# A change to a kernel

A Trainium2 kernel in Tile. Each change is traced through the code before it is run; then its result is given, and at the end why.

## The inputs

From the reference program:

~~~python
kernel_name = 'mk_pixart_seq_d1_seqx_r4_5fe24f'
~~~

The reference program's inputs, by name, type and shape:

~~~text
x: float32 [16, 256, 256]
cond_1024: float32 [16, 256]
ctx_1024: float32 [16, 256, 256]
L0_xcond_W_mod: float32 [256, 1536]
L0_xcond_b_mod: float32 [1536]
L0_xcond_W_qkv: float32 [256, 768]
L0_xcond_b_qkv: float32 [768]
L0_xcond_W_proj: float32 [256, 256]
L0_xcond_b_proj: float32 [256]
L0_xcond_W_qc: float32 [256, 256]
L0_xcond_b_qc: float32 [256]
L0_xcond_W_kvc: float32 [256, 512]
L0_xcond_b_kvc: float32 [512]
L0_xcond_W_cproj: float32 [256, 256]
L0_xcond_b_cproj: float32 [256]
L0_xcond_W_mlp1: float32 [256, 1024]
L0_xcond_b_mlp1: float32 [1024]
L0_xcond_W_mlp2: float32 [1024, 256]
L0_xcond_b_mlp2: float32 [256]
~~~

## The kernel

This version passes the check below. Parts that the changes do not touch are left out, as marked.

~~~python
from collections import defaultdict
from itertools import islice, zip_longest
from contextlib import ExitStack
import concourse.bass as bass
import concourse.tile as tile
from concourse import mybir
from concourse.masks import make_identity
from concourse._compat import with_exitstack
F32 = mybir.dt.float32
F32R = mybir.dt.float32r
AF = mybir.ActivationFunctionType
ALU = mybir.AluOpType
AX = mybir.AxisListType
P = 128
EPS = 1e-6
@with_exitstack
def pixart_block(
    ctx: ExitStack,
    tc: tile.TileContext,
    x, cond, ctxt,
    W_mod, b_mod, W_qkv, W_proj, b_proj, W_qc, W_kvc,
    W_cproj, b_cproj, W_mlp1, W_mlp2, b_mlp2, bias_rows,
    out,
):
    nc = tc.nc
    B, N, H = x.shape
    NH = 16
    HD = H // NH
    SCALE = HD ** -0.5
    NT = N // P
    KC = H // P
    MLP = W_mlp1.shape[1]
    NF = MLP // P
    class InOrder:
        def __init__(self, eng, on):
            self.eng, self.on = eng, on
        def __getattr__(self, op):
            f = getattr(self.eng, op)
            def issue(*a, **k):
                i = f(*a, **k)
                return tc.keep_in_program_order(i) if self.on else i
            return issue
    E_ = {'M': ((-17, -12, -10, -1, 1), (0, 3, 4, 7, 9), (8, 11, 13, 15)), 'CUT': 8, 'LN': {'s': 'pool', 'c': 'pool', 'q': 'pool'}, 'ON': (1, 1, 1), 'L0': -16, 'L1': 1, 'S0': -7, 'A0': 0, 'T0': 1, 'H': (7, 11, 14, 15), 'S1': 5, 'A1': 7, 'L2': 9, 'T1': 9, 'S2': 32, 'AP': 23, 'DV': (0, 1), 'HP': (0, 0), 'BZ': {}, 'AV': {1: [(1, 2), (1, 3)], 9: [(0, 0), (0, 1)]}, 'AHEAD': (0, 0, 0, 0, 0, 2), 'W1P': [(-9, 1), (-8, 1), (-7, 1), (-6, 1), (-5, 1), (-5, 5), (-4, 1), (-4, 3), (-4, 5), (-3, 1), (-3, 3), (-3, 5), (-2, 1)], 'W2P': [(-4, 7), (-3, 0), (-3, 4), (-3, 6), (-3, 7), (-2, 2), (-2, 4), (-2, 6), (-1, 0), (-1, 1)], 'XP': 1, 'IL': 1, 'MF': 0, 'SH': 4, 'RAMP': 1, 'HA': 1, 'MP': 16, 'W': (7, 1, 0, 0), 'PRE': 'z0qp z0kp load silu b10 turn L0a L0b brow scale sc1 hik L0d shift T0t lok T0h T0l bk hiq loq K0a K0b K0x0 K0x1 K0y0p K0y1p bq K0l Q0a K0l0 K0l1 Q0b L1a L1b Q0x0 Q0y0p Q0x1 Q0y1p Q0l Q0l0 Q0l1 L1d T1t T1h hiv T1l K1a K1b lov z1k z1q K1x0 K1x1 Q1a K1l Q1b K1l0 K1l1 Q1x0 Q1x1 ld2 Q1l Q1l0 Q1l1 V0a V0b one0 z2kp z2qp vone ld3', 'SL': {(-1, 0): 'one1 one2', (-1, 1): 'ld4', (-1, 2): 'bv', (-1, 5): 'rest', (-1, 7): 'rest', (0, 0): 'rest', (0, 1): 'rest', (0, 2): 'rest', (0, 4): 'rest', (0, 5): 'rest', (0, 6): 'rest', (1, 1): 'rest', (1, 3): 'rest'}}
    PE = InOrder(nc.tensor, True)
    ACT, DVE, POOL, SP = (InOrder(e, True) for e in (nc.scalar, nc.vector, nc.gpsimd, nc.sync))
    const = ctx.enter_context(tc.tile_pool(name="const", bufs=1))
    work = ctx.enter_context(tc.tile_pool(name="work", bufs=2))
    dram = ctx.enter_context(tc.tile_pool(name="dram", bufs=2, space=bass.MemoryType.DRAM))
    psum = ctx.enter_context(tc.tile_pool(name="psum", bufs=2, space=bass.MemoryType.PSUM))
    LONG, SHORT = "gen", "tr"
    ps_turn = [0]
    def ps_gen(name, tag=None):
        if tag is None and ps_turn[0] is not None:
            ps_turn[0] ^= 1
            tag = (SHORT, LONG)[ps_turn[0]]
        tag = tag or SHORT
        return psum.tile([P, 512], F32, tag=tag, name=name, bufs=2)
    wz = const.tile([P, P], F32, name="wz")
    DVE.memset(wz, 0.0)
    ident = const.tile([P, P], F32, name="ident")
    make_identity(nc, ident)
    mhalf = const.tile([P, 2], F32, name="mhalf")
    POOL.memset(mhalf, -0.5)
    big = [const.tile([P, 2, 8, N], F32R, name=f"big{i}") for i in range(3)]
    vts = [const.tile([P, NT, NH, 32], F32, name=f"v{i}") for i in range(3)]
    wself = const.tile([P, 16, H], F32R, name="wself")
    ones = const.tile([8, N], F32, name="ones")
    DVE.memset(ones, 1.0)
    BMOD, BQKV, BQC, BKVC, BM1 = 0, 12, 18, 20, 24
    ct_ = work.tile([B, 2, H], F32, tag="qkh", name="c_sb", bufs=3)
    c_sb, th = ct_[:, 0], ct_[:, 1]
    SP.dma_start(c_sb, cond)
    X = {}
    def tok(ap, b):
        return ap[b].rearrange("(t p) h -> p t h", p=P)
    def load_x(b):
        X[b] = work.tile([P, NT, H], F32, tag="x", name=f"x_{b}", bufs=5)
        SP.dma_start(X[b], tok(x, b))
    brow = const.tile([32, P], F32, name="brow")
    def stage(w_ap, c0, name, tag="pt", bufs=5, t=None):
        if t is None:
            t = work.tile([P, KC, H], F32, tag=tag, name=name, bufs=bufs)
        SP.dma_start(t, w_ap[:, c0:c0 + H].rearrange("(k p) c -> p k c", p=P))
        return t
    def split(hi, lo, src, eng=POOL, hp=0):
        (DVE, POOL, ACT)[E_['HP'][hp]].tensor_copy(hi, src) if E_['HP'][hp] < 2 else ACT.copy(hi, src)
        eng.tensor_tensor(lo, src, hi, ALU.subtract)
    def wtile(name, c):
        return [const.tile([P, KC, c], F32R, name=f"{name}{s}") for s in ("h", "l")]
# ... lines 90 to 92 left out
    cpT = const.tile([P, 12, B], F32, name="cpT")
    bqkv = const.tile([P, 6, B], F32, name="bqkv")
    sc1 = const.tile([P, 2, 2, B], F32, name="sc1")
    bT = const.tile([P, 32], F32, name="bT")
    sT = const.tile([P, KC, B], F32, name="sT")
    cb = const.tile([P, H], F32, name="cb")
    gd = dram.tile([B, 4, H], F32, name="gd", bufs=1)
    cd = dram.tile([1, H], F32, name="cd", bufs=1)
    def cols(dst, src, rhs, bias, name):
        pst = ps_gen(f"ps_{name}")
        n = 0
        for w in src:
            for t in range(w.shape[2] // P):
                for k in range(KC):
                    PE.matmul(pst[:, n * B:(n + 1) * B], w[:, k, t * P:(t + 1) * P], rhs[:, k],
                              start=(k == 0), stop=(k == KC - 1))
                n += 1
        DVE.tensor_tensor(dst, pst[:, :n * B].rearrange("p (n b) -> p n b", b=B),
                          bias.unsqueeze(2).to_broadcast([P, n, B]), ALU.add)
    def cols_wide(dst, w, lhs, bias, name):
        row = work.tile([B, H], F32, tag="xg", name=f"row_{name}")
        pst = ps_gen(f"ps_{name}")
        for k in range(KC):
            PE.matmul(pst[:B, :H], lhs[:, k], w[:, k], start=(k == 0), stop=(k == KC - 1))
        ACT.copy(row, pst[:B, :H])
        yield
        pst = ps_gen(f"psc_{name}")
        for n in range(KC):
            PE.transpose(pst[:, n * B:(n + 1) * B], row[:, n * P:(n + 1) * P], ident[:B, :B])
        DVE.tensor_tensor(dst, pst[:, :KC * B].rearrange("p (n b) -> p n b", b=B),
                          bias.unsqueeze(2).to_broadcast([P, KC, B]), ALU.add)
    def busy(n):
        for _ in range(n):
            PE.matmul(st[:, 0, :P], wz, wz, start=True, stop=True)
    st = psum.tile([P, 2, 512], F32, tag="st", name="st", bufs=1)
    ts = [work.tile([P, 2, KC, H], F32, tag="pt", name=f"wf{i}", bufs=5) for i in range(3)]
    wm0, wm1, wk, wq, wv = (ts[i // 2][:, i % 2] for i in range(5))
    dummy = const.tile([P, 2], F32, name="dummy")
    def f_load():
        X[0] = work.tile([P, NT, H], F32, tag="x", name="x_0", bufs=5)
        ACT.dma_start(X[0], tok(x, 0))
        stage(W_mod, H, "", t=wm1)
        SP.dma_start(brow, bias_rows)
        stage(W_qkv, H, "", t=wk)
        stage(W_mod, 0, "", t=wm0)
        stage(W_qkv, 0, "", t=wq)
        load_x(1)
        stage(W_qkv, 2 * H, "", t=wv)
    def f_silu():
        ACT.activation(dummy, mhalf, AF.Tanh)
        ACT.activation(th, c_sb, AF.Tanh, scale=0.5)
        DVE.scalar_tensor_tensor(th, th, 1.0, c_sb, ALU.add, ALU.mult)
    def f_turn():
        pst = ps_gen("ps_silu")
        for k in range(KC):
            PE.transpose(pst[:, k * B:(k + 1) * B], th[:, k * P:(k + 1) * P], ident[:B, :B])
        ACT.mul(sT.rearrange("p k b -> p (k b)"), pst[:, :KC * B], 0.5)
    def f_brow():
        pst = ps_gen("ps_brow")
        PE.transpose(pst[:, :32], brow, ident[:32, :32])
        ACT.copy(bT, pst[:, :32])
    def f_scale():
        cols(cpT[:, 2:4], [wm1], sT, bT[:, BMOD + 2:BMOD + 4], "scale")
    def f_sc1():
        DVE.tensor_scalar(sc1[:, 0], cpT[:, 2:4], 1.0, None, ALU.add)
    def f_shift():
        cols(cpT[:, 0:2], [wm0], sT, bT[:, BMOD:BMOD + 2], "shift")
    def f_b(i):
        w = (wq, wk, wv)[i]
        cols(bqkv[:, 2 * i:2 * i + 2], [w], cpT, bT[:, BQKV + 2 * i:BQKV + 2 * i + 2], "b" + "qkv"[i])
    def f_hi(i):
        ACT.copy((Wq, Wk, Wv)[i][0], (wq, wk, wv)[i])
    def f_lo(i):
        w = (Wq, Wk, Wv)[i]
        (POOL if i < 2 else DVE).tensor_tensor(w[1], (wq, wk, wv)[i], w[0], ALU.subtract)
    def setup_rest():
        gb = work.tile([B, 2, 2, H], F32, tag="pt", name="gb", bufs=5)
        gA, bb = gb[:, 0], gb[:, 1]
        bc = const.tile([1, H], F32, name="bc")
# ... lines 172 to 179 left out
        yield
        pst = ps_gen("ps_ga")
        for k in range(KC):
            PE.matmul(pst[:B, :H], sT[:, k], wg[:, k], start=(k == 0), stop=(k == KC - 1))
        DVE.tensor_tensor(gA[:, 0], pst[:B, :H], bb[:, 0], ALU.add)
        yield
        pst = ps_gen("ps_pb")
        for k in range(KC):
            PE.matmul(pst[:B, :H], bqkv[:, 4 + k], wp[:, k], start=(k == 0), stop=(k == KC - 1))
        DVE.tensor_tensor(gA[:, 1], pst[:B, :H], bb[:, 1], ALU.add)
        DVE.tensor_tensor(gA[:, 1], gA[:, 1], gA[:, 0], ALU.mult)
# ... lines 191 to 200 left out
        pst = ps_gen("ps_cb")
# ... lines 202 to 209 left out
    def layernorm(src, name):
        o = Box()
        def stats():
            o.st = work.tile([P, NT, 6], F32, tag="bnst", name=f"st_{name}")
            for t in range(NT):
                DVE.bn_stats(o.st[:, t], src()[:, t])
        def rstd(power=True):
            o.mv = work.tile([P, NT, 2], F32, tag="bnmv", name=f"mv_{name}")
            for t in range(NT):
                DVE.bn_aggr(o.mv[:, t], o.st[:, t])
            o.rs = work.tile([P, NT], F32, tag="rstd", name=f"rs_{name}")
            DVE.tensor_scalar(o.rs, o.mv[:, :, 1], EPS, None, ALU.add)
            if power:
                o.pow()
        def pow():
            POOL.tensor_tensor(o.rs, o.rs, mhalf, ALU.pow)
        def apply(eng=E_['LN'].get(name[0])):
            o.xn = work.tile([P, NT, H], F32, tag="xn", name=f"xn_{name}", bufs=3)
            if eng == "act":
                nb = work.tile([P, NT], F32, tag="nb", name=f"nb_{name}")
# ... lines 230 to 238 left out
        o.steps, o.pow = [stats, rstd, apply], pow
        return o
    def transposed(src, name, scale=None, pool=False):
        o = Box()
        def turn():
            o.ps = ps_gen(f"psT_{name}", SHORT)
            for f in range(KC):
                for t in range(NT):
                    PE.transpose(o.ps[:, f * N + t * P:f * N + (t + 1) * P],
                                 src()[:, t, f * P:(f + 1) * P], ident)
        def high():
            hi = work.tile([P, KC, N], F32R, tag="xTh", name=f"xTh_{name}", bufs=5)
            lo = work.tile([P, KC, N], F32R, tag="xTl", name=f"xTl_{name}", bufs=5)
            o.xT = (hi, lo)
            if scale is None:
                ACT.copy(hi.rearrange("p k n -> p (k n)"), o.ps)
            else:
                for f in range(KC):
                    ACT.activation(hi[:, f], o.ps[:, f * N:(f + 1) * N], AF.Identity, scale=scale[f])
        def low():
            hi, lo = o.xT
            if scale is None:
                DVE.tensor_tensor(lo.rearrange("p k n -> p (k n)"), o.ps,
                                  hi.rearrange("p k n -> p (k n)"), ALU.subtract)
            else:
                for f in range(KC):
                    DVE.scalar_tensor_tensor(lo[:, f], o.ps[:, f * N:(f + 1) * N], scale[f],
                                             hi[:, f], ALU.mult, ALU.subtract)
        def low_pool():
            hi, lo = o.xT
            y = work.tile([P, KC, N], F32, tag="y", name=f"y_{name}", bufs=2)
            if scale is None:
                ACT.copy(y.rearrange("p k n -> p (k n)"), o.ps)
            else:
                for f in range(KC):
                    ACT.activation(y[:, f], o.ps[:, f * N:(f + 1) * N], AF.Identity, scale=scale[f])
            POOL.tensor_tensor(lo, y, hi, ALU.subtract)
        o.parts = [turn, high, low]
        o.low_pool = low_pool
        o.turn, o.high, o.low = turn, high, low_pool if pool else low
        return o
    def mm3(dst, W, f, xT):
        n = 0
        for k in range(KC):
            for a, b in ((W[0], xT[0]), (W[0], xT[1]), (W[1], xT[0])):
                PE.matmul(dst, a[:, k, f * P:(f + 1) * P], b[:, k],
                          start=(n == 0), stop=(n == 3 * KC - 1))
                n += 1
    def mm3_tok(dst, xT, t, W, kn=KC, start=True, stop=True):
        n = 0
        for k in range(kn):
            for a, b in ((xT[0], W[0]), (xT[0], W[1]), (xT[1], W[0])):
                PE.matmul(dst, a[:, k, t * P:(t + 1) * P], b[:, k],
                          start=(start and n == 0), stop=(stop and n == 3 * kn - 1))
                n += 1
    def lane(o, half):
        rows = slice(half * 64, half * 64 + 64)
        for low in (False, True):
            for f in range(2):
                for k in range(KC):
                    for a, b in (((1, 0),) if low else ((0, 0), (0, 1))):
                        xT, W = o.src.xT, o.W
                        x_, w_ = xT[a][rows, k], W[b][rows, k]
                        if o.tok:
                            x_ = x_[:, f * P:(f + 1) * P]
                        else:
                            w_ = w_[:, f * P:(f + 1) * P]
                        PE.matmul(o.ps[:, f * N:(f + 1) * N], *((x_, w_) if o.tok else (w_, x_)),
                                  start=o.fresh, stop=(half == 1 and low and k == KC - 1),
                                  skip_group_check=True)
                        o.fresh = False
                        yield
    def lanes(x, y):
        if x:
            x.ps, x.fresh = ps_gen(f"ps_{x.name}", LONG), True
        return zip_longest(*(lane(o, half) for half, o in enumerate((x, y)) if o))
    def run(steps, n=12):
        for _ in islice(steps, n):
            pass
    def to_stack(W, src, bias, dst, which, name):
        o = Box()
        lo_row = (2, 1)[which]
        o.W, o.src, o.tok, o.name = W, src, False, name
        def first():
            o.ps = ps_gen(f"ps_{name}")
            mm3(o.ps[:, 0:N], W, 0, src.xT)
        def second():
            mm3(o.ps[:, N:], W, 1, src.xT)
            high()
        def high():
            o.hi = work.tile([P, KC, N], F32R, tag="qkh", name=f"h_{name}", bufs=3)
            for f in range(KC):
                ACT.activation(o.hi[:, f], o.ps[:, f * N:(f + 1) * N], AF.Identity, bias=bias[f])
        def low():
            o.lo = work.tile([P, KC, N], F32R, tag="qkl", name=f"l_{name}", bufs=3)
            for f in range(KC):
                DVE.scalar_tensor_tensor(o.lo[:, f], o.ps[:, f * N:(f + 1) * N], bias[f], o.hi[:, f],
                                         ALU.add, ALU.subtract)
        def low_pool():
            o.lo = work.tile([P, KC, N], F32R, tag="qkl", name=f"l_{name}", bufs=3)
            y = work.tile([P, KC, N], F32, tag="A", name=f"y_{name}", bufs=1)
            for f in range(KC):
                ACT.activation(y[:, f], o.ps[:, f * N:(f + 1) * N], AF.Identity, bias=bias[f])
            POOL.tensor_tensor(o.lo, y, o.hi, ALU.subtract)
        def send(f, part, q=SP):
            row = f * 64 + ((0, 3 - lo_row)[part] if part < 2 else lo_row)
            q.dma_start(dst[row:row + 4 * HD - 3:4].bitcast(F32), (o.hi if part < 2 else o.lo)[:, f].bitcast(F32))
        def send_all():
            for part in range(3):
                for f in range(KC):
                    send(f, part)
        o.send = send
        o.parts = [first, second, low]
        o.low_pool = low_pool
        o.high, o.low = high, low
        o.send_high = lambda: [send(f, part) for part in range(2) for f in range(KC)]
        o.send_low = lambda: [send(f, 2) for f in range(KC)]
        o.steps = [first, second, lambda: (low(), send_all())]
        return o
    def to_v(W, src, vt, name):
        o = Box()
        o.W, o.src, o.tok, o.name = W, src, True, f"v_{name}"
        def first():
            o.ps = ps_gen(f"psv_{name}")
            mm3_tok(o.ps[:, 0:H], src.xT, 0, W)
        def second():
            mm3_tok(o.ps[:, H:], src.xT, 1, W)
            keep()
        def keep():
            ACT.copy(vt[:, :, :, 0:HD], o.ps.rearrange("p (t h i) -> p t h i", t=NT, h=NH))
        o.steps = [first, second]
        o.keep = keep
        return o
    X1 = {}
    G = {}
    X2d = dram.tile([B, N, H], F32, name="x2d", bufs=1)
    def load(u):
        if u.kind == "s":
            load_x(u.b)
        else:
            u.ct = work.tile([P, NT, H], F32, tag="c", name=f"c_{u.b}")
            SP.dma_start(u.ct, tok(ctxt, u.b))
    def bc_t(ap):
        return ap.unsqueeze(1).to_broadcast([P, NT, H])
    def build_pre(u):
        b = u.b
        u.mx = None
        if u.kind == "s":
            ln = layernorm(lambda: X[b], f"s{b}")
            u.ln = [ln]
            T = transposed(lambda: ln.xn, f"s{b}", [sc1[:, 0, f, b:b + 1] for f in range(KC)])
            u.T = [T]
            u.K = to_stack(Wk, T, [bqkv[:, 2 + f, b:b + 1] for f in range(KC)], u.k, 1, f"k{b}")
            u.Q = to_stack(Wq, T, [bqkv[:, f, b:b + 1] for f in range(KC)], u.q, 0, f"q{b}")
            u.V = to_v(Wv, T, u.v, f"s{b}")
        else:
            lc = layernorm(lambda: u.ct, f"c{b}")
            lx = layernorm(lambda: X1[b], f"q{b}")
            u.ln = [lc, lx]
            Tc = transposed(lambda: lc.xn, f"c{b}", pool=True)
            Tx = transposed(lambda: lx.xn, f"q{b}", pool=True)
            u.T = [Tc, Tx]
            u.K = to_stack(Wkc, Tc, [bT[:, BKVC + f:BKVC + f + 1] for f in range(KC)], u.k, 1, f"kc{b}")
            u.Q = to_stack(Wqc, Tx, [bT[:, BQC + f:BQC + f + 1] for f in range(KC)], u.q, 0, f"qc{b}")
            u.V = to_v(Wvc, Tc, u.v, f"c{b}")
    def build_post(u):
        b, name = u.b, f"{u.kind}{u.b}"
        W = Wp if u.kind == "s" else Wcp
        o = Box()
        def begin():
            if u.kind == "c":
                return
            G[b] = work.tile([P, 2, H], F32, tag="g", name=f"g_{b}", bufs=3)
            SP.dma_start(G[b].rearrange("p a h -> p (a h)"),
                         gd[b, 0:2].rearrange("a h -> (a h)").partition_broadcast(P))
        def gate():
            if u.kind == "c":
                return
            o.xg = work.tile([P, NT, H], F32, tag="xg", name=f"xg_{b}")
            POOL.tensor_tensor(o.xg, X[b], bc_t(G[b][:, 1]), ALU.add)
        def turn(hf):
            o.ps = ps_gen(f"psA{hf}_{name}", SHORT)
            for t in range(NT):
                for r in range(2):
                    PE.transpose(o.ps[:, (2 * t + r) * P:(2 * t + r + 1) * P],
                                 u.oT[hf][:, r, t * P:(t + 1) * P], ident)
        def norm(hf):
            if hf == 0:
                o.A = work.tile([P, NT, H], F32, tag="A", name=f"A_{name}", bufs=1)
            pv = o.ps.rearrange("p (x h c) -> p x h c", x=4, h=4)
            rc = work.tile([P, 4, 4, 1], F32, tag="rc", name=f"rc{hf}_{name}")
            DVE.reciprocal(rc, pv[:, :, :, HD:HD + 1])
            A = o.A.rearrange("p t (r f) -> p (t r) f", r=2)[:, :, 64 * hf:64 * hf + 64]
            DVE.tensor_tensor(A.rearrange("p x (h i) -> p x h i", h=4),
                              pv[:, :, :, 0:HD], rc.to_broadcast([P, 4, 4, HD]), ALU.mult)
        aT = transposed(lambda: o.A, f"a{name}", pool=True)
        def proj(t):
            if t == 0:
                o.ps = ps_gen(f"psP_{name}")
            mm3_tok(o.ps[:, t * H:(t + 1) * H], aT.xT, t, W)
        def end():
            t1 = work.tile([P, NT, H], F32, tag="t1", name=f"t1_{name}")
            o.t1 = t1
            ACT.copy(t1.rearrange("p t h -> p (t h)"), o.ps)
        def add():
            t1 = o.t1
            if u.kind == "s":
                POOL.tensor_tensor(t1, t1, bc_t(G[b][:, 0]), ALU.mult)
                X1[b] = work.tile([P, NT, H], F32, tag="x1", name=f"x1_{b}", bufs=5)
                POOL.tensor_tensor(X1[b], o.xg, t1, ALU.add)
            else:
                POOL.tensor_tensor(t1, t1, X1[b], ALU.add)
                o.out = t1
        def store():
            if u.kind == "c":
                SP.dma_start(tok(X2d, b), o.out)
        o.W, o.src, o.tok, o.name = W, aT, True, f"P_{name}"
        o.aT, o.begin, o.gate, o.turn, o.norm, o.proj, o.end, o.add, o.store = aT, begin, gate, turn, norm, proj, end, add, store
        u.post = o
        o.hurry = u.kind == "s" and b in (0, B - 1)
    def heads(g):
        return [(par, 2 * g + j) for j in range(2) for par in range(2)]
    sp = psum.tile([P, 2, 512], F32, tag="s", name="s", bufs=1)
    turn_of_s = [0]
    def s_tile(u, g, par, t, bank=None):
        alone = bank is None
        if alone:
            turn_of_s[0] ^= 1
            bank = turn_of_s[0]
        for j in range(2):
            PE.matmul(sp[:, bank, j * N:(j + 1) * N],
                      u.q[par * 64:par * 64 + 63, 2 * g + j, t * P:(t + 1) * P],
                      u.k[par * 64:par * 64 + 63, 2 * g + j, :], start=True, stop=True)
            if j == 0:
                yield
        if u.mx is None:
            u.mx = work.tile([P, 2, 2, 4, NT], F32, tag="mx", name=f"mx_{u.n}", bufs=3)
        mx = u.mx.rearrange("p f r a t -> p r f a t")
        a = slice(2 * (g % 2), 2 * (g % 2) + 2)
        if alone:
            DVE.tensor_reduce(mx[:, par, g // 2, a, t], sp[:, bank].rearrange("p (j n) -> p j n", j=2),
                              AX.X, ALU.max)
        elif bank == 1:
            DVE.tensor_reduce(mx[:, :, g // 2, a, t], sp.rearrange("p r (j n) -> p r j n", j=2),
                              AX.X, ALU.max)
        yield
    def m_part(u, hf):
        pst = ps_gen(f"psm_{u.n}_{hf}", SHORT)
        PE.transpose(pst[:16, :P], u.mx[:, hf].rearrange("p r a t -> p (r a t)"), ident)
        m = work.tile([16, P], F32R, tag="m", name=f"m_{u.n}_{hf}", bufs=1)
        ACT.mul(m, pst[:16, :P], -1.0)
        for par in range(2):
            SP.dma_start(u.q[par * 64 + 63:par * 64 + 64, 4 * hf:4 * hf + 4, :].bitcast(F32),
                         m[par * 8:(par + 1) * 8].bitcast(F32))
    def t_part(u, pair, par):
        for c in range(NT):
            PE.matmul(st[:, par, c * N:(c + 1) * N],
                      u.k[par * 64:par * 64 + 64, pair, c * P:(c + 1) * P],
                      u.q[par * 64:par * 64 + 64, pair, :], start=True, stop=True)
            if c == 0:
                yield
        yield
    def exp(u, pair):
        u.pt[pair] = work.tile([P, 2, NT, N], F32, tag="pt", name=f"pt_{u.n}_{pair}", bufs=5)
        ACT.activation(u.pt[pair].rearrange("p r c n -> p (r c n)"), st.rearrange("p r n -> p (r n)"),
                       AF.Exp, scale=SCALE)
    later = []
    def exps():
        for f in later:
            f()
        later.clear()
    def in_turn(*pieces):
        for _ in range(2):
            for f in pieces:
                next(f)
    def av_part(u, g):
        if g % 2 == 0:
            u.po = ps_gen(f"o_{u.n}_{g}", SHORT).rearrange("p (g n) -> p g n", g=2)
        for c in range(NT):
            for h in range(4):
                par, pair = g % 2, g // 2 * 4 + h
                PE.matmul(u.po[h * 32:(h + 1) * 32, g % 2], u.v[:, c, par * 8 + pair], u.pt[pair][:, par, c],
                          start=(c == 0), stop=(c == NT - 1), tile_position=(0, h * 32))
        if g % 2 == 1:
            oT = work.tile([P, 2, N], F32, tag="oT", name=f"oT_{u.n}_{g}")
            last = u.n == nu - 1 and g == 3
            (DVE.tensor_copy if last else ACT.copy)(oT.rearrange("p g n -> p (g n)"),
                                                    u.po.rearrange("p g n -> p (g n)"))
            u.oT.append(oT)
# ... lines 528 to 532 left out
    units = []
# ... lines 534 to 536 left out
        u.qk, u.v = big[n % 3], vts[n % 3]
# ... lines 538 to 541 left out
    M = {}
    def mlp_load(b):
        m = M[b] = Box()
        m.h, m.hT = {}, {}
        m.xt = work.tile([P, NT, H], F32, tag="x", name=f"x2_{b}", bufs=5)
        SP.dma_start(m.xt, tok(X2d, b))
        m.ln = layernorm(lambda: m.xt, f"m{b}")
    def mlp_bias(b):
        POOL.tensor_tensor(M[b].xt, M[b].xt, bc_t(cb), ALU.add)
    def mlp_stats(b):
        M[b].ln.steps[0]()
        M[b].ln.steps[1]()
    def mlp_apply(b):
        M[b].ln.steps[2]("dve")
    def mlp_residual(b):
        m = M[b]
        m.g = work.tile([P, 2, H], F32, tag="g", name=f"gm_{b}", bufs=3)
        SP.dma_start(m.g.rearrange("p a h -> p (a h)"),
                     gd[b, 2:4].rearrange("a h -> (a h)").partition_broadcast(P))
        m.xg = work.tile([P, NT, H], F32, tag="xg", name=f"xmg_{b}")
        DVE.tensor_tensor(m.xg, m.xt, bc_t(m.g[:, 1]), ALU.add)
    def mlp_T(b):
        m = M[b]
        pst = ps_gen(f"psT_m{b}", SHORT)
# ... lines 566 to 569 left out
        y = work.tile([P, KC, N], F32, tag="y", name=f"xTf_m{b}", bufs=2)
# ... lines 571 to 581 left out
        m.xT = (hi, lo)
    NCH = NF // 2
    def mlp_first(b, c, park=None):
        ph = ps_gen(f"ph_{b}_{c}", LONG).rearrange("p (j n) -> p j n", j=2)
        for j in range(2):
            mm3(ph[:, j], W1, 2 * c + j, M[b].xT)
        if park is not None:
            kept = work.tile([P, 2, N], F32, tag=park[0], name=f"hk_{b}_{c}", bufs=park[1])
            for j in range(2):
                f = BM1 + 2 * c + j
                DVE.tensor_scalar(kept[:, j], ph[:, j], bT[:, f:f + 1], None, ALU.add)
            ph = kept
        M[b].h[c] = ph
    def mlp_gelu(b, c):
        ph = M[b].h.pop(c)
        hf = work.tile([P, 2, N], F32, tag="pt", name=f"hf_{b}_{c}", bufs=5)
        hh = work.tile([P, 2, N], F32R, tag="qkh", name=f"hh_{b}_{c}", bufs=3)
        hl = work.tile([P, 2, N], F32R, tag="qkl", name=f"hl_{b}_{c}", bufs=3)
# ... lines 600 to 607 left out
        M[b].hT[c] = (hh, hl)
    def mlp_second(b, c):
# ... lines 610 to 616 left out
        if c == NCH - 1:
            t1 = work.tile([P, NT, H], F32, tag="t1", name=f"mt_{b}")
            for t in range(NT):
                DVE.tensor_tensor(t1[:, t], m.po[t], m.g[:, 0], ALU.mult)
            y = work.tile([P, NT, H], F32, tag="x1", name=f"y_{b}", bufs=5)
            DVE.tensor_tensor(y, m.xg, t1, ALU.add)
            SP.dma_start(tok(out, b), y)
    W1P, W2P = E_['W1P'], E_['W2P']
    W1 = [wself[:, 8 * i:8 * i + 8].rearrange("p (k c) h -> p k (c h)", k=KC) for i in range(2)]
    W2 = [big[2][:, 0], big[2][:, 1]]
    def mlp_w1():
# ... lines 628 to 639 left out
        def cut(j):
            c = slice(j * H, (j + 1) * H)
            split(W1[0][:, :, c], W1[1][:, :, c], wf[j], hp=1)
# ... lines 643 to 658 left out
        next(m, None)
        DVE.tensor_scalar(sc1[:, 1], cpT[:, 8:10], 1.0, None, ALU.add)
    def mlp_w2():
        wf = []
        for j in range(4):
            wf.append(work.tile([P, 2, H], F32, tag="x", name=f"w2_{j}", bufs=5))
# ... lines 665 to 667 left out
        gB, bb = [work.tile([B, 2, H], F32, tag="c", name=n) for n in ("gB", "bb2")]
# ... lines 669 to 673 left out
        yield
        pst = ps_gen("ps_gm")
        for k in range(KC):
            PE.matmul(pst[:B, :H], sT[:, k], wgm[:, k], start=(k == 0), stop=(k == KC - 1))
        DVE.tensor_tensor(gB[:, 0], pst[:B, :H], bb[:, 0], ALU.add)
        DVE.tensor_tensor(gB[:, 1], bb[:, 1], gB[:, 0], ALU.mult)
        SP.dma_start(gd[:, 2:4], gB)
    for u in units:
        build_pre(u)
        build_post(u)
    at = defaultdict(list)
    w1, w2, rest = mlp_w1(), mlp_w2(), setup_rest()
    u0, u1 = units[:2]
    def one_rows(i):
        for par in range(2):
            SP.dma_start(big[i][par * 64 + 63:par * 64 + 64, 1].bitcast(F32), ones)
    u2 = units[2]
    word = {}
    for n, v in (("0", u0), ("1", u1), ("2", u2)):
        for c in "KQV":
            o = getattr(v, c)
            for k, f in zip("abc", o.steps):
                word[c + n + k] = f
        for k, f in zip("abc", v.ln[0].steps):
            word["L" + n + k] = f
        word["L" + n + "d"] = lambda v=v: v.ln[0].steps[2]("dve")
        word["L" + n + "e"] = lambda v=v: v.ln[0].steps[2]("act")
        word["T" + n + "a"] = lambda v=v: (v.T[0].turn(), v.T[0].high())
        word["T" + n + "b"] = v.T[0].low
    for n, v in (("0", u0), ("1", u1), ("2", u2)):
        word["T" + n + "t"], word["T" + n + "h"], word["T" + n + "l"] = v.T[0].parts
        word["T" + n + "p"] = v.T[0].low_pool
        for c in "KQ":
            o = getattr(v, c)
            word[c + n + "l"] = o.parts[2]
            word[c + n + "p"] = o.low_pool
            for f in range(KC):
                for q, k in enumerate("xyl"):
                    word[f"{c}{n}{k}{f}"] = lambda o=o, q=q, f=f: o.send(f, q)
                    word[f"{c}{n}{k}{f}p"] = lambda o=o, q=q, f=f: o.send(f, q, POOL)
            word[c + n + "s"] = lambda o=o: [o.send(f, q) for f in range(KC) for q in range(3)]
    for n in range(2):
        for i in range(16):
            word[f"s{n}.{i}"] = lambda n=n, i=i: in_turn(s_tile(units[n], i // 4, i // 2 % 2, i % 2))
        for h in range(2):
            word[f"m{n}.{h}"] = lambda n=n, h=h: m_part(units[n], h)
    for n in range(3):
        word[f"one{n}"] = lambda n=n: one_rows(n)
    for n in range(3):
        for h, c in enumerate("qk"):
            for e, q in (("", DVE), ("p", POOL)):
                word[f"z{n}{c}{e}"] = lambda n=n, h=h, q=q: q.memset(big[n][:, h].bitcast(F32), 0.0)
    for n in range(40):
        word[f"b{n}"] = lambda n=n: busy(n)
    for n in (2, 3, 4):
        word[f"ld{n}"] = lambda n=n: load(units[n])
    word["rest"] = lambda: next(rest, None)
    word["vone"] = lambda: [POOL.memset(v[:, :, :, HD:], 1.0) for v in vts]
    for n, f in (("load", f_load), ("silu", f_silu), ("turn", f_turn), ("brow", f_brow),
                 ("scale", f_scale), ("sc1", f_sc1), ("shift", f_shift)):
        word[n] = f
    for i in range(3):
        for n, f in (("b", f_b), ("hi", f_hi), ("lo", f_lo)):
            word[n + "qkv"[i]] = lambda f=f, i=i: f(i)
    for w in E_['PRE'].split():
        word[w]()
    for p, ws in E_['SL'].items():
        at[p] += [word[w] for w in ws.split()]
    ACT.on, POOL.on, SP.on = E_['ON']
    at_end = defaultdict(list)
    def end(p, f, *a):
        at_end[p // 16 - 1, p % 16].append(lambda: f(*a))
    for b, ps in enumerate(E_['M']):
        for p, f in zip(ps, (mlp_load, mlp_bias, mlp_stats, mlp_apply, mlp_T)):
            end(p, f, b)
    for c, p in enumerate(E_['H']):
        end(p, mlp_first, 0, c, (("c", 2), ("x1", 5))[c // 2])
    def unit(n):
        return units[n] if 0 <= n < nu else None
    def visit(n, k):
        v, e = unit(n + 1), k
        s = []
        if v:
            s = [s_tile(v, e // 2, par, e % 2, par) for par in range(2)]
        if n < 0:
            in_turn(*s)
            return
        t = [t_part(units[n], k, par) for par in range(2)]
        in_turn(*s)
        in_turn(*t)
        later.append(lambda: exp(units[n], k))
    def beat(n, k):
        cur, prev, nxt = unit(n), unit(n - 1), unit(n + 1)
        q2, q3, q4 = (v if v and v.n >= m else None
                      for v, m in zip(map(unit, (n + 2, n + 3, n + 4)), (1, 2, 3)))
        p1, p2, p3 = (v and v.post for v in map(unit, (n - 1, n - 2, n - 3)))
        whole = n > nu - 4
        if n - 2 > nu - 5:
            p2 = None
        if n - 3 > nu - 5 or p3 and p3.hurry:
            p3 = None
        soon = q3 if n < 0 else None
        q3T = q3 if not soon else None
        lc = q4 if q4 and q4.kind == "c" else None
        ls = q4 if q4 and q4.kind == "s" else None
        lx = q3 if q3 and q3.kind == "c" else None
        late = lx and lx.b in (0, 1, B - 2, B - 1)
        early = lc if lc and lc.b not in (0, 1, B - 2, B - 1) else None
        qk = q2 if n >= 0 else None
        if k == 0 and qk:
            qk.K.high()
            qk.K.send_high()
        if k == 2 and p2:
            p2.end()
        if k == 4 and qk:
            qk.Q.high()
            qk.Q.send_high()
        if k == 6 and q2:
            q2.V.keep()
        visit(n, k)
        if k == 0:
            if cur:
                m_part(cur, 1)
            exps()
            if prev:
                av_part(prev, 2)
                av_part(prev, 3)
            if qk:
                qk.K.low()
                qk.K.send_low()
            if p3:
                p3.add()
            if ls and n > 0:
                load(ls)
            if lc:
                lc.ln[0].steps[0]()
            if p1:
                p1.gate()
        elif k == 1:
            exps()
            run(lanes(qk and qk.Q, p2))
            if lc:
                lc.ln[0].steps[1]()
                lc.ln[0].steps[2]()
            if soon:
                soon.ln[0].steps[0]()
        elif k == 2:
            exps()
            if prev:
                p1.turn(1)
            if q3T:
                q3T.T[0].turn()
                q3T.T[0].high()
            if p2 and p2.hurry:
                p2.add()
            if soon:
                soon.ln[0].steps[1]()
                soon.ln[0].steps[2]()
        elif k == 3:
            exps()
            if q3T and q3T.kind == "s":
                q3T.T[0].low()
            if prev:
                p1.norm(1)
            run(lanes(q2 and q2.V, qk and qk.Q))
            if q3T and q3T.kind == "c":
                q3T.T[0].low()
        elif k == 4:
            if nxt:
                m_part(nxt, 0)
            exps()
            if cur:
                av_part(cur, 0)
                av_part(cur, 1)
            if prev:
                p1.aT.turn()
                p1.aT.high()
            if soon:
                soon.T[0].turn()
                soon.T[0].high()
                soon.T[0].low()
            if qk:
                qk.Q.low()
                qk.Q.send_low()
            if p3:
                p3.store()
            if late:
                for f in lx.ln[1].steps:
                    f()
            if ls:
                ls.ln[0].steps[0]()
                ls.ln[0].steps[1](False)
        elif k == 5:
            exps()
            run(lanes(q3 and q3.K, q2 and q2.V))
            if prev:
                p1.aT.low()
            if ls:
                ls.ln[0].pow()
                ls.ln[0].steps[2]()
            if early:
                early.ln[1].steps[0]()
            v = unit(n + 5)
            if v and v.kind == "c":
                load(v)
        elif k == 6:
            exps()
            if cur:
                cur.post.begin()
                cur.post.turn(0)
            if lx:
                lx.T[1].turn()
                lx.T[1].high()
            if early:
                early.ln[1].steps[1]()
                early.ln[1].steps[2]()
            if prev and whole:
                p1.proj(0)
                p1.proj(1)
        elif k == 7:
            exps()
            run(lanes(None if whole else p1, q3 and q3.K))
            if prev and whole:
                p1.end()
# ... lines 898 to 901 left out
            if lx:
                lx.T[1].low()
    ps_turn[0] = None
    for n in range(-1, nu):
# ... lines 906 to 921 left out
    pst = iter([lambda: o.turn(1), lambda: o.norm(1),
                lambda: (o.aT.turn(), o.aT.high()), o.aT.low,
                lambda: o.proj(0), lambda: o.proj(1), lambda: (o.end(), o.add(), o.store())])
# ... lines 925 to 951 left out
_P = 'L0_xcond_'
_INS = ['x', 'cond_1024', 'ctx_1024'] + [_P + n for n in (
    'W_mod', 'b_mod', 'W_qkv', 'W_proj', 'b_proj', 'W_qc', 'W_kvc',
    'W_cproj', 'b_cproj', 'W_mlp1', 'W_mlp2', 'b_mlp2')] + ['bias_rows']
_OUTS = [((16, 256, 256), 'float32')]
def _layout(inputs):
    import numpy as _np
    def heads_inner(a):
        s = a.shape
        return a.reshape(s[:-1] + (s[-1] // 128, 8, 16)).swapaxes(-1, -2).reshape(s)
# ... lines 962 to 969 left out
def kernel(**inputs):
# ... lines 971 to 977 left out
    for name, a in _layout(inputs).items():
        arrays[f"in_{name}_dram"] = a
        args.append(nc.dram_tensor(f"in_{name}_dram", a.shape, _mybir.dt.from_np(a.dtype), kind="ExternalInput").ap())
    for i, (shape, dtype) in enumerate(_OUTS):
        dt = _mybir.dt.from_np(_np.dtype(dtype))
        args.append(nc.dram_tensor(f"out_{i}_dram", shape, dt, kind="ExternalOutput").ap())
# ... lines 984 to 988 left out
~~~

## The check

Each version is built for the chip and then run in the instruction-level simulator with its race detector on. The run must end, and the outputs must be finite and agree with the reference within bounds. A version can fail by a data race, a semaphore race, a deadlock, NaN or inf, wrong values, a read of memory that it has not written, or a refusal by the build. The simulator fills memory that was never written with NaN and refuses most reads of bytes that still belong to an earlier tile. Tile gives a tile its slot at its first write; tiles of one tag take their slots in the order in which the code first writes them, while other ready work may be reordered; a deadlock over slots is found when the kernel is built.

## Change 1, to the kernel above

~~~diff
--- before.py
+++ after.py
@@ -40,7 +40,7 @@
                 i = f(*a, **k)
                 return tc.keep_in_program_order(i) if self.on else i
             return issue
-    E_ = {'M': ((-17, -12, -10, -1, 1), (0, 3, 4, 7, 9), (8, 11, 13, 15)), 'CUT': 8, 'LN': {'s': 'pool', 'c': 'pool', 'q': 'pool'}, 'ON': (1, 1, 1), 'L0': -16, 'L1': 1, 'S0': -7, 'A0': 0, 'T0': 1, 'H': (7, 11, 14, 15), 'S1': 5, 'A1': 7, 'L2': 9, 'T1': 9, 'S2': 32, 'AP': 23, 'DV': (0, 1), 'HP': (0, 0), 'BZ': {}, 'AV': {1: [(1, 2), (1, 3)], 9: [(0, 0), (0, 1)]}, 'AHEAD': (0, 0, 0, 0, 0, 2), 'W1P': [(-9, 1), (-8, 1), (-7, 1), (-6, 1), (-5, 1), (-5, 5), (-4, 1), (-4, 3), (-4, 5), (-3, 1), (-3, 3), (-3, 5), (-2, 1)], 'W2P': [(-4, 7), (-3, 0), (-3, 4), (-3, 6), (-3, 7), (-2, 2), (-2, 4), (-2, 6), (-1, 0), (-1, 1)], 'XP': 1, 'IL': 1, 'MF': 0, 'SH': 4, 'RAMP': 1, 'HA': 1, 'MP': 16, 'W': (7, 1, 0, 0), 'PRE': 'z0qp z0kp load silu b10 turn L0a L0b brow scale sc1 hik L0d shift T0t lok T0h T0l bk hiq loq K0a K0b K0x0 K0x1 K0y0p K0y1p bq K0l Q0a K0l0 K0l1 Q0b L1a L1b Q0x0 Q0y0p Q0x1 Q0y1p Q0l Q0l0 Q0l1 L1d T1t T1h hiv T1l K1a K1b lov z1k z1q K1x0 K1x1 Q1a K1l Q1b K1l0 K1l1 Q1x0 Q1x1 ld2 Q1l Q1l0 Q1l1 V0a V0b one0 z2kp z2qp vone ld3', 'SL': {(-1, 0): 'one1 one2', (-1, 1): 'ld4', (-1, 2): 'bv', (-1, 5): 'rest', (-1, 7): 'rest', (0, 0): 'rest', (0, 1): 'rest', (0, 2): 'rest', (0, 4): 'rest', (0, 5): 'rest', (0, 6): 'rest', (1, 1): 'rest', (1, 3): 'rest'}}
+    E_ = {'M': ((-17, -12, -10, -1, 1), (0, 3, 4, 7, 9), (8, 11, 13, 15)), 'CUT': 8, 'LN': {'s': 'pool', 'c': 'pool', 'q': 'pool'}, 'ON': (1, 1, 1), 'L0': -16, 'L1': 1, 'S0': -7, 'A0': 0, 'T0': 1, 'H': (7, 11, 14, 15), 'S1': 5, 'A1': 7, 'L2': 9, 'T1': 9, 'S2': 32, 'AP': 23, 'DV': (0, 1), 'HP': (0, 0), 'BZ': {}, 'AV': {1: [(1, 2), (1, 3)], 9: [(0, 0), (0, 1)]}, 'AHEAD': (0, 0, 0, 0, 0, 2), 'W1P': [(-9, 1), (-8, 1), (-7, 1), (-6, 1), (-5, 1), (-5, 5), (-4, 1), (-4, 3), (-4, 5), (-3, 1), (-3, 3), (-3, 5), (-2, 1)], 'W2P': [(-4, 7), (-3, 0), (-3, 4), (-3, 6), (-3, 7), (-2, 2), (-2, 4), (-2, 6), (-1, 0), (-1, 1)], 'XP': 1, 'IL': 1, 'MF': 0, 'SH': 4, 'RAMP': 1, 'HA': 1, 'MP': 16, 'W': (7, 1, 0, 0), 'PRE': 'z0qp z0kp load silu b10 brow L0a turn L0b b4 L0d scale T0t sc1 hik lok T0h T0l b4 shift b4 hiq L1a L1b bk loq K0a K0b K0x0 K0x1 K0y0p K0y1p L1d T1t K0l T1h K0l0 K0l1 Q0a Q0b bq Q0x0 Q0y0p Q0x1 Q0y1p T1l Q0l Q0l0 Q0l1 z1kp z1qp K1a K1b hiv lov Q1a Q1b K1x0 K1x1 K1l K1l0 K1l1 ld2 Q1x0 Q1x1 Q1l Q1l0 Q1l1 V0a V0b bv b5 one0 vone ld3 z2kp z2qp', 'SL': {(-1, 0): 'one1 one2 c4', (-1, 1): 'ld4 L2a V1a', (-1, 2): 'L2b L2c V1b', (-1, 3): 'c5', (-1,4): 'M0 c4', (-1, 5): 'T2t T2h T2l c3', (-1, 6): 'L3a K2a', (-1, 7): 'K2m L3b rest L3p L3c c2', (0, 0): 'rest d4', (0, 1): 'rest', (0, 2): 'd3', (0, 3): 'rest', (0, 4): 'rest', (0, 5): 'rest', (0, 6): 'rest', (1, 1): 'rest', (1, 3): 'rest', (1, 5): 'rest', (30, 0): 'd3', (30, 1): 'd2', (30, 2): 'd3', (31, 1): 'd2'}}
     PE = InOrder(nc.tensor, True)
     ACT, DVE, POOL, SP = (InOrder(e, True) for e in (nc.scalar, nc.vector, nc.gpsimd, nc.sync))
     const = ctx.enter_context(tc.tile_pool(name="const", bufs=1))
@@ -98,8 +98,12 @@
     cb = const.tile([P, H], F32, name="cb")
     gd = dram.tile([B, 4, H], F32, name="gd", bufs=1)
     cd = dram.tile([1, H], F32, name="cd", bufs=1)
+    st = psum.tile([P, 2, 512], F32, tag="st", name="st", bufs=1)
+    sp = psum.tile([P, 2, 512], F32, tag="s", name="s", bufs=1)
+    spots = []
     def cols(dst, src, rhs, bias, name):
-        pst = ps_gen(f"ps_{name}")
+        pst = st[:, len(spots) % 2, 2 * B * len(spots):]
+        spots.append(name)
         n = 0
         for w in src:
             for t in range(w.shape[2] // P):
@@ -121,10 +125,9 @@
             PE.transpose(pst[:, n * B:(n + 1) * B], row[:, n * P:(n + 1) * P], ident[:B, :B])
         DVE.tensor_tensor(dst, pst[:, :KC * B].rearrange("p (n b) -> p n b", b=B),
                           bias.unsqueeze(2).to_broadcast([P, KC, B]), ALU.add)
-    def busy(n):
+    def busy(n, where):
         for _ in range(n):
-            PE.matmul(st[:, 0, :P], wz, wz, start=True, stop=True)
-    st = psum.tile([P, 2, 512], F32, tag="st", name="st", bufs=1)
+            PE.matmul(where[:, :P], wz, wz, start=True, stop=True)
     ts = [work.tile([P, 2, KC, H], F32, tag="pt", name=f"wf{i}", bufs=5) for i in range(3)]
     wm0, wm1, wk, wq, wv = (ts[i // 2][:, i % 2] for i in range(5))
     dummy = const.tile([P, 2], F32, name="dummy")
@@ -143,12 +146,12 @@
         ACT.activation(th, c_sb, AF.Tanh, scale=0.5)
         DVE.scalar_tensor_tensor(th, th, 1.0, c_sb, ALU.add, ALU.mult)
     def f_turn():
-        pst = ps_gen("ps_silu")
+        pst = st[:, 1, 480:]
         for k in range(KC):
             PE.transpose(pst[:, k * B:(k + 1) * B], th[:, k * P:(k + 1) * P], ident[:B, :B])
         ACT.mul(sT.rearrange("p k b -> p (k b)"), pst[:, :KC * B], 0.5)
     def f_brow():
-        pst = ps_gen("ps_brow")
+        pst = sp[:, 1, :32]
         PE.transpose(pst[:, :32], brow, ident[:32, :32])
         ACT.copy(bT, pst[:, :32])
     def f_scale():
@@ -320,10 +323,12 @@
         lo_row = (2, 1)[which]
         o.W, o.src, o.tok, o.name = W, src, False, name
         def first():
-            o.ps = ps_gen(f"ps_{name}")
+            o.ps = ps_gen(f"ps_{name}", LONG)
             mm3(o.ps[:, 0:N], W, 0, src.xT)
+        def third():
+            mm3(o.ps[:, N:], W, 1, src.xT)
         def second():
-            mm3(o.ps[:, N:], W, 1, src.xT)
+            third()
             high()
         def high():
             o.hi = work.tile([P, KC, N], F32R, tag="qkh", name=f"h_{name}", bufs=3)
@@ -349,6 +354,7 @@
                     send(f, part)
         o.send = send
         o.parts = [first, second, low]
+        o.third = third
         o.low_pool = low_pool
         o.high, o.low = high, low
         o.send_high = lambda: [send(f, part) for part in range(2) for f in range(KC)]
@@ -359,7 +365,7 @@
         o = Box()
         o.W, o.src, o.tok, o.name = W, src, True, f"v_{name}"
         def first():
-            o.ps = ps_gen(f"psv_{name}")
+            o.ps = ps_gen(f"psv_{name}", SHORT)
             mm3_tok(o.ps[:, 0:H], src.xT, 0, W)
         def second():
             mm3_tok(o.ps[:, H:], src.xT, 1, W)
@@ -458,7 +464,6 @@
         o.hurry = u.kind == "s" and b in (0, B - 1)
     def heads(g):
         return [(par, 2 * g + j) for j in range(2) for par in range(2)]
-    sp = psum.tile([P, 2, 512], F32, tag="s", name="s", bufs=1)
     turn_of_s = [0]
     def s_tile(u, g, par, t, bank=None):
         alone = bank is None
@@ -724,9 +729,16 @@
             for e, q in (("", DVE), ("p", POOL)):
                 word[f"z{n}{c}{e}"] = lambda n=n, h=h, q=q: q.memset(big[n][:, h].bitcast(F32), 0.0)
     for n in range(40):
-        word[f"b{n}"] = lambda n=n: busy(n)
+        word[f"b{n}"] = lambda n=n: busy(n, sp[:, 0])
+        word[f"d{n}"] = lambda n=n: busy(n, ps_gen("ps_warm", SHORT))
+        word[f"c{n}"] = lambda n=n: busy(n, st[:, 1])
     for n in (2, 3, 4):
         word[f"ld{n}"] = lambda n=n: load(units[n])
+    word["K2m"] = u2.K.third
+    u3 = units[3]
+    for k, f in zip("abpc", (u3.ln[0].steps[0], lambda: u3.ln[0].steps[1](False), u3.ln[0].pow, u3.ln[0].steps[2])):
+        word["L3" + k] = f
+    word["M0"] = lambda: m_part(u0, 0)
     word["rest"] = lambda: next(rest, None)
     word["vone"] = lambda: [POOL.memset(v[:, :, :, HD:], 1.0) for v in vts]
     for n, f in (("load", f_load), ("silu", f_silu), ("turn", f_turn), ("brow", f_brow),
@@ -763,6 +775,9 @@
         in_turn(*t)
         later.append(lambda: exp(units[n], k))
     def beat(n, k):
+        if n < 0:
+            visit(n, k)
+            return
         cur, prev, nxt = unit(n), unit(n - 1), unit(n + 1)
         q2, q3, q4 = (v if v and v.n >= m else None
                       for v, m in zip(map(unit, (n + 2, n + 3, n + 4)), (1, 2, 3)))
@@ -772,22 +787,20 @@
             p2 = None
         if n - 3 > nu - 5 or p3 and p3.hurry:
             p3 = None
-        soon = q3 if n < 0 else None
-        q3T = q3 if not soon else None
+        q3T = q3
         lc = q4 if q4 and q4.kind == "c" else None
         ls = q4 if q4 and q4.kind == "s" else None
         lx = q3 if q3 and q3.kind == "c" else None
         late = lx and lx.b in (0, 1, B - 2, B - 1)
         early = lc if lc and lc.b not in (0, 1, B - 2, B - 1) else None
-        qk = q2 if n >= 0 else None
-        if k == 0 and qk:
-            qk.K.high()
-            qk.K.send_high()
+        if k == 0 and q2:
+            q2.K.high()
+            q2.K.send_high()
         if k == 2 and p2:
             p2.end()
-        if k == 4 and qk:
-            qk.Q.high()
-            qk.Q.send_high()
+        if k == 4 and q2:
+            q2.Q.high()
+            q2.Q.send_high()
         if k == 6 and q2:
             q2.V.keep()
         visit(n, k)
@@ -798,9 +811,9 @@
             if prev:
                 av_part(prev, 2)
                 av_part(prev, 3)
-            if qk:
-                qk.K.low()
-                qk.K.send_low()
+            if q2:
+                q2.K.low()
+                q2.K.send_low()
             if p3:
                 p3.add()
             if ls and n > 0:
@@ -811,12 +824,10 @@
                 p1.gate()
         elif k == 1:
             exps()
-            run(lanes(qk and qk.Q, p2))
+            run(lanes(q2 and q2.Q, p2))
             if lc:
                 lc.ln[0].steps[1]()
                 lc.ln[0].steps[2]()
-            if soon:
-                soon.ln[0].steps[0]()
         elif k == 2:
             exps()
             if prev:
@@ -826,16 +837,13 @@
                 q3T.T[0].high()
             if p2 and p2.hurry:
                 p2.add()
-            if soon:
-                soon.ln[0].steps[1]()
-                soon.ln[0].steps[2]()
         elif k == 3:
             exps()
             if q3T and q3T.kind == "s":
                 q3T.T[0].low()
             if prev:
                 p1.norm(1)
-            run(lanes(q2 and q2.V, qk and qk.Q))
+            run(lanes(q2 and q2.V, q2 and q2.Q))
             if q3T and q3T.kind == "c":
                 q3T.T[0].low()
         elif k == 4:
@@ -848,13 +856,9 @@
             if prev:
                 p1.aT.turn()
                 p1.aT.high()
-            if soon:
-                soon.T[0].turn()
-                soon.T[0].high()
-                soon.T[0].low()
-            if qk:
-                qk.Q.low()
-                qk.Q.send_low()
+            if q2:
+                q2.Q.low()
+                q2.Q.send_low()
             if p3:
                 p3.store()
             if late:
~~~

### Trace

1. The diff, hunk by hunk.
 - `E_`: new `PRE` order (`brow` ahead of `turn`; `b4` inserted; `Q0a Q0b bq` in place of `bq K0l Q0a ... Q0b`; `bv` moved into `PRE`), and a new `SL` table for beats (-1, 0) to (-1, 7), (0, *), (1, 5), (30, *), (31, 1).
 - `st` and `sp` (PSUM, two banks each) are created earlier; `cols` takes `st[:, len(spots) % 2, 2 * B * len(spots):]` in place of a `ps_gen` tile.
 - `busy` takes a target; `f_turn` uses `st[:, 1, 480:]` and `f_brow` uses `sp[:, 1, :32]`.
 - `to_stack.first` is on tag `gen`, with a new `third`; `to_v.first` is on tag `tr`.
 - New words `d/c`, `K2m`, `L3a/b/p/c`, `M0`.
 - `beat` returns after `visit` for n < 0; `soon` and `qk` are removed.

2. Spots. B is 16, from `_OUTS` `(16, 256, 256)`, so each call starts 32 columns further on. In `PRE` order, `scale` takes bank 0 columns 0:32, `shift` bank 1 32:64, `bk` bank 0 64:96, `bq` bank 1 96:128, `bv` bank 0 128:160. Each call has n = 2 column blocks of 16, that is 32 columns, so no spot spills over. `f_turn` writes 2 × 16 = 32 columns at 480:512 of bank 1, which exactly fits the bank.

3. Does a `start=True` in a shared bank destroy a sum? The Trainium skill says on its PSUM page that such a matmul clears the written-bits of the bank over its quadrants, not the data. In `cols` each pair k = 0, 1 is issued back to back on PE, and PE is wrapped with `InOrder(nc.tensor, True)`. No `busy` falls between the two. Finished columns keep their data, and that closes the question. Accesses by different engines to one bank of `st` are within one tensor and are serialized.

4. Filler targets. `c4`, `c5`, `c3`, `c2` write `st[:, 1]` columns 0:128 at n = -1. `visit` returns for n < 0 before any `t_part`, so no live scores are in `st`. The earlier `shift` and `bq` columns have been traced with their DVE read beforehand. `b4` and `b10` write `sp[:, 0]` before the first `s_tile`, which starts afresh. `f_brow` reads `sp[:, 1]` columns that PE has just written. Whether left-out parts of `setup_rest` or `mlp_w1` call `cols` while `st` holds scores cannot be seen.

5. Beats at n = -1. The removed work was V of unit 1, layernorm and transposes of unit 2, K of unit 2, layernorm of unit 3 and `m_part(nxt, 0)`. The replacements are `V1a`, `V1b` (the latter runs `keep`); `L2a L2b L2c`; `T2t T2h T2l`; `K2a` then `K2m`; `L3a L3b L3p L3c`; and `M0`. At n = 0, k = 0 `q2.K.high()` reads the `o.ps` made by `K2a` and `K2m`. `K2m` is `third`, without `high`, so K is not evacuated twice. The `rest` count is 10 before and 10 after. A possible load of unit 4 at the old k = 5 depends on its kind, which is left out, but `ld4` still stands at (-1, 1).

6. Readers in `PRE`, each against its writer. `turn` writes `sT` before `scale` reads it. `brow` writes `bT` before `scale`. `sc1` comes before `T0h`, which reads it as the scale; `T0t` does not need it. `shift` fills `cpT[:, 0:2]` before `bk`. `hik lok` come before `K0a`, `hiq loq` before `Q0a`, and `hiv lov` before `V0a`. `bk` writes `bqkv[:, 2:4]` before `K0b`. All of these hold.

7. The same for Q of unit 0. The new order reads `Q0a Q0b bq Q0x0`. Through `zip("abc", o.steps)`, `Q0b` is `second`, which after the change is `third()` then `high()`. `high` issues `ACT.activation(o.hi[:, f], ..., AF.Identity, bias=bias[f])`. For Q the list is `[bqkv[:, f, b:b + 1] for f in range(KC)]`, so with b = 0 the reads are `bqkv[:, 0, 0:1]` and `bqkv[:, 1, 0:1]`.

8. Who writes `bqkv[:, 0:2]`? `f_b(i)` writes `bqkv[:, 2 * i:2 * i + 2]`: `bk` (i = 1) writes 2:4, `bv` (i = 2) writes 4:6, and only `bq` (i = 0) writes 0:2. `bq` is traced after `Q0b`. Before the change it stood ahead of both `Q0a` and `Q0b`. No printed memset touches `bqkv`, and `bufs=1` in `const` gives it its own storage.

9. Could the scheduler put `bq` first and save it? Tile takes dependencies in the order of the trace: the activation is a read, and the DVE write of `bq` follows it as a write after a read, so that write must wait for the activation. The reversed order is thus enforced. `bk` has already written columns 2:4 and so given the tile its slot, so the read has an address but no bytes written at 0:2.

10. Consequence: `o.hi` of Q0 is built from two columns per partition that hold the NaN fill. `Q0l`, which comes after `bq`, cannot mend the high part, and `Q0x0` and the other sends carry it to `big[0]`. The scores of unit 0 would then be NaN if the run went on. The read itself comes first, as an activation operand.

11. Remaining places. `z1kp z1qp` come before `K1x0`. `K1b` and `Q1b` come after both biases. `bv` in `PRE` has `wv` and `cpT` ready. `one0` follows `z0kp`, and `vone` writes the columns from `HD` on, apart from `keep`. For tags, `gen` and `tr` have two slots each, and K, Q and V evacuate within their own words; no waiting cycle shows in the printed lines. The `d` words allocate a short-lived `tr` tile whose only user is PE.

12. Weighing. The spots in `st`, the fillers and the moved beats close on the printed lines. The order `Q0b` before `bq` is certain on every schedule and comes in the preamble, ahead of any attention unit. The forecast is a read of `bqkv[:, 0:2]` before anything has written it, with NaN as its visible effect should the simulator report the value rather than the read.

Verdict before the run: it reads memory that it has not written, or goes out of bounds (chance of passing: 4 in 100).

### Result

The version read memory that it had not written, or went out of bounds.

~~~text
RuntimeError: Attempt to read data for sbuf tensor bqkv_96 (id: 28) accessed memory that's uninitialized
~~~

## Trying a fix

Steps 7 to 9 found this: the uninitialized read of sbuf tensor `bqkv_96` is the bias of `Q0b`, ahead of `bq`, the only writer of columns 0:2. A repair must trace `bq` before the `high()` that ends `Q0b`; the `PRE` string, whose new order set it off, is the place.

~~~diff
--- before.py
+++ after.py
@@ -41,5 +41,5 @@
                 return tc.keep_in_program_order(i) if self.on else i
             return issue
-    E_ = {'M': ((-17, -12, -10, -1, 1), (0, 3, 4, 7, 9), (8, 11, 13, 15)), 'CUT': 8, 'LN': {'s': 'pool', 'c': 'pool', 'q': 'pool'}, 'ON': (1, 1, 1), 'L0': -16, 'L1': 1, 'S0': -7, 'A0': 0, 'T0': 1, 'H': (7, 11, 14, 15), 'S1': 5, 'A1': 7, 'L2': 9, 'T1': 9, 'S2': 32, 'AP': 23, 'DV': (0, 1), 'HP': (0, 0), 'BZ': {}, 'AV': {1: [(1, 2), (1, 3)], 9: [(0, 0), (0, 1)]}, 'AHEAD': (0, 0, 0, 0, 0, 2), 'W1P': [(-9, 1), (-8, 1), (-7, 1), (-6, 1), (-5, 1), (-5, 5), (-4, 1), (-4, 3), (-4, 5), (-3, 1), (-3, 3), (-3, 5), (-2, 1)], 'W2P': [(-4, 7), (-3, 0), (-3, 4), (-3, 6), (-3, 7), (-2, 2), (-2, 4), (-2, 6), (-1, 0), (-1, 1)], 'XP': 1, 'IL': 1, 'MF': 0, 'SH': 4, 'RAMP': 1, 'HA': 1, 'MP': 16, 'W': (7, 1, 0, 0), 'PRE': 'z0qp z0kp load silu b10 brow L0a turn L0b b4 L0d scale T0t sc1 hik lok T0h T0l b4 shift b4 hiq L1a L1b bk loq K0a K0b K0x0 K0x1 K0y0p K0y1p L1d T1t K0l T1h K0l0 K0l1 Q0a Q0b bq Q0x0 Q0y0p Q0x1 Q0y1p T1l Q0l Q0l0 Q0l1 z1kp z1qp K1a K1b hiv lov Q1a Q1b K1x0 K1x1 K1l K1l0 K1l1 ld2 Q1x0 Q1x1 Q1l Q1l0 Q1l1 V0a V0b bv b5 one0 vone ld3 z2kp z2qp', 'SL': {(-1, 0): 'one1 one2 c4', (-1, 1): 'ld4 L2a V1a', (-1, 2): 'L2b L2c V1b', (-1, 3): 'c5', (-1,4): 'M0 c4', (-1, 5): 'T2t T2h T2l c3', (-1, 6): 'L3a K2a', (-1, 7): 'K2m L3b rest L3p L3c c2', (0, 0): 'rest d4', (0, 1): 'rest', (0, 2): 'd3', (0, 3): 'rest', (0, 4): 'rest', (0, 5): 'rest', (0, 6): 'rest', (1, 1): 'rest', (1, 3): 'rest', (1, 5): 'rest', (30, 0): 'd3', (30, 1): 'd2', (30, 2): 'd3', (31, 1): 'd2'}}
+    E_ = {'M': ((-17, -12, -10, -1, 1), (0, 3, 4, 7, 9), (8, 11, 13, 15)), 'CUT': 8, 'LN': {'s': 'pool', 'c': 'pool', 'q': 'pool'}, 'ON': (1, 1, 1), 'L0': -16, 'L1': 1, 'S0': -7, 'A0': 0, 'T0': 1, 'H': (7, 11, 14, 15), 'S1': 5, 'A1': 7, 'L2': 9, 'T1': 9, 'S2': 32, 'AP': 23, 'DV': (0, 1), 'HP': (0, 0), 'BZ': {}, 'AV': {1: [(1, 2), (1, 3)], 9: [(0, 0), (0, 1)]}, 'AHEAD': (0, 0, 0, 0, 0, 2), 'W1P': [(-9, 1), (-8, 1), (-7, 1), (-6, 1), (-5, 1), (-5, 5), (-4, 1), (-4, 3), (-4, 5), (-3, 1), (-3, 3), (-3, 5), (-2, 1)], 'W2P': [(-4, 7), (-3, 0), (-3, 4), (-3, 6), (-3, 7), (-2, 2), (-2, 4), (-2, 6), (-1, 0), (-1, 1)], 'XP': 1, 'IL': 1, 'MF': 0, 'SH': 4, 'RAMP': 1, 'HA': 1, 'MP': 16, 'W': (7, 1, 0, 0), 'PRE': 'z0qp z0kp load silu b10 brow L0a turn L0b b4 L0d scale T0t sc1 hik lok T0h T0l b4 shift b4 hiq L1a L1b bk loq K0a K0b K0x0 K0x1 K0y0p K0y1p L1d T1t K0l T1h K0l0 K0l1 bq Q0a Q0b Q0x0 Q0y0p Q0x1 Q0y1p T1l Q0l Q0l0 Q0l1 z1kp z1qp K1a K1b hiv lov Q1a Q1b K1x0 K1x1 K1l K1l0 K1l1 ld2 Q1x0 Q1x1 Q1l Q1l0 Q1l1 V0a V0b bv b5 one0 vone ld3 z2kp z2qp', 'SL': {(-1, 0): 'one1 one2 c4', (-1, 1): 'ld4 L2a V1a', (-1, 2): 'L2b L2c V1b', (-1, 3): 'c5', (-1,4): 'M0 c4', (-1, 5): 'T2t T2h T2l c3', (-1, 6): 'L3a K2a', (-1, 7): 'K2m L3b rest L3p L3c c2', (0, 0): 'rest d4', (0, 1): 'rest', (0, 2): 'd3', (0, 3): 'rest', (0, 4): 'rest', (0, 5): 'rest', (0, 6): 'rest', (1, 1): 'rest', (1, 3): 'rest', (1, 5): 'rest', (30, 0): 'd3', (30, 1): 'd2', (30, 2): 'd3', (31, 1): 'd2'}}
     PE = InOrder(nc.tensor, True)
     ACT, DVE, POOL, SP = (InOrder(e, True) for e in (nc.scalar, nc.vector, nc.gpsimd, nc.sync))
~~~

With `bq` ahead of `Q0a`, its DVE write of `bqkv[:, 0:2]` precedes both bias reads of `Q0b`, and `shift` has already supplied `cpT[:, 0:2]`. The order of `bk`, `bq`, `bv` is unchanged, so every spot in `st` stays where it was, and no tile is added. The remaining risk is a fault that the first one hid, in the moved `rest` calls or the beats at n = -1, which rest partly on left-out lines; it looks small. Chance of passing: 88 in 100.

The patched version passed the check.

The pass confirms that the order of `bq` and `Q0b` was the only fault that the check meets; the patched version was not run on a chip. The patch cures the fault by tracing the writer first. It gives up the issue of the matmuls of `Q0a` and `Q0b` on PE ahead of the four of `bq`. `Q0a bq Q0b` would also put the write first and keep `Q0a` ahead, but it was not run.

## Why change 1 failed

The rule is that Tile takes dependencies in the order of the trace: a write traced after a read waits for it and cannot supply it. Before the change `bq` stood ahead of `Q0a` and `Q0b`, which protected the bias read in `high`.

A chip would be exposed too (not run): the bias would be whatever those bytes held. `Q0l` computes `ps + bias - hi` after `bq`, so a small finite leftover would be largely cancelled by the low part, while a NaN or a huge value would ruin the queries of unit 0.

The trace in hindsight. Steps 7 and 8 decided it, and step 9 rightly closed the escape by reordering. Recounted: `cols` starts at 0, 32, 64, 96 and 128 with 32 columns each; `f_turn` fills 480:512; `rest` occurs 10 times before and after. Step 11 is too broad in saying that K, Q and V evacuate within their own words: `K2a` and `K2m` leave their `gen` tile to `q2.K.high()` and `q2.K.low()` at n = 0, k = 0, as step 5 has it for `high`, and the low parts of K0 and Q0 read theirs in `K0l` and `Q0l`. This has no part in the fault. Step 10 describes what follows a NaN fill; the run stopped at the read, so that spread was not run. Steps 4 and 5 left doubts on unseen lines (`cols` calls inside `setup_rest` or `mlp_w1`, the kind of unit 4). The failing run does not settle them. The patched version moves one word of `PRE` and leaves the `st` spots, fillers and shortened beats as they were, so its pass shows that they satisfy the check together, without showing what the unseen lines hold.

To carry over. When a word list that sets issue order is rearranged, expand each word to its last sub-step (here `second` ends in `high()`) and check that every part of a tile it reads, here the bias columns, has its writer earlier in the trace.
